# A change to a kernel

A Trainium2 kernel in raw Bass. Each change is traced through the code before it is run; then its result is given, and at the end why.

## The inputs

The reference program's inputs, by name, type and shape:

~~~text
x: float32 [4, 512, 512]
cond_2048: float32 [4, 512]
pos_BxS: int32 [4, 512]
mask_1x1xSxS_ff0: float32 [1, 1, 512, 512]
L0_cond_Wqkv: float32 [1536, 512]
L0_cond_q_bias: float32 [512]
L0_cond_v_bias: float32 [512]
L0_cond_scale_mul_log: float32 [1, 16, 1, 1]
L0_cond_Wproj: float32 [512, 512]
L0_cond_bproj: float32 [512]
L0_cond_Wada: float32 [3072, 512]
L0_cond_bada: float32 [3072]
L0_cond_Wfc1: float32 [2048, 512]
L0_cond_bfc1: float32 [2048]
L0_cond_Wfc2: float32 [512, 2048]
L0_cond_bfc2: float32 [512]
L1_cond_W_ada: float32 [1024, 512]
L1_cond_b_ada: float32 [1024]
L1_cond_Wq: float32 [512, 512]
L1_cond_Wkd: float32 [128, 512]
L1_cond_Wku: float32 [128, 128]
L1_cond_Wvu: float32 [128, 128]
L1_cond_Wo: float32 [512, 512]
L2_cond_ln1_w: float32 [512]
L2_cond_ln1_tw: float32 [512, 512]
L2_cond_ln2_w: float32 [512]
L2_cond_ln2_tw: float32 [512, 512]
L2_cond_Wq: float32 [512, 512]
L2_cond_Wk: float32 [64, 512]
L2_cond_Wv: float32 [64, 512]
L2_cond_Wo: float32 [512, 512]
L2_cond_Wg: float32 [2048, 512]
L2_cond_Wu: float32 [2048, 512]
L2_cond_Wd: float32 [512, 2048]
L3_cond_W1: float32 [8, 64, 256]
L3_cond_b1: float32 [8, 256]
L3_cond_W2: float32 [8, 256, 64]
L3_cond_b2: float32 [8, 64]
L3_cond_emb_W: float32 [512, 1024]
L3_cond_emb_b: float32 [1024]
L3_cond_ln_g: float32 [512]
L3_cond_ln_b: float32 [512]
L3_cond_out_W: float32 [512, 512]
L3_cond_out_b: float32 [512]
~~~

## The kernel

This version passes the check below. Parts that the changes do not touch are left out, as marked.

~~~python
from contextlib import ExitStack
import numpy as np
import concourse.bass as bass
from concourse import mybir
F32 = mybir.dt.float32
F32R = mybir.dt.float32r
I32 = mybir.dt.int32
ALU = mybir.AluOpType
ACT = mybir.ActivationFunctionType
AX = mybir.AxisListType
P = 128
B, T, C = 4, 512, 512
NT = T // P
NK = C // P
HID = 2048
BLK = 256
BIG = 3.0e38
COLS = 32
KB = 1024
ROOM = 72 * KB
(L0_SCALE1, L0_SHIFT1, L0_SCALE2, L0_SHIFT2, L1_SCALE, L1_SHIFT, L2_SCALE1, L2_SCALE2,
 L3_SCALE, L3_SHIFT) = range(10)
NMOD = 10
MOD_COND = (0, 1, 2, 3, 8, 9)
def f32(ap):
    return ap.bitcast(F32)
class Scope:
    def __init__(self, nc, ctx, tag):
        self.nc, self.ctx, self.tag, self.sems = nc, ctx, tag, []
    def sb(self, name, shape, dt=F32):
        return self.ctx.enter_context(self.nc.sbuf_tensor(f"{self.tag}_{name}", shape, dt))
    def room(self, R, name, shape, offset, dt=F32):
        return self.at(name, shape, dt, R.W0 + offset)
    def at(self, name, shape, dt, offset):
        return self.nc.alloc_sbuf_tensor_at(f"{self.tag}_{name}", shape, dt, offset=offset)
    def ps(self, name, shape, dt=F32):
        return self.ctx.enter_context(self.nc.psum_tensor(f"{self.tag}_{name}", shape, dt))
# ... lines 38 to 49 stand in the diff
    v.tensor_scalar(y.bitcast(I32), it, -1.0, float(magic), ALU.mult, ALU.add)
    v.drain()
def rsqrt_newton(v, y, x, a, it):
    v.tensor_tensor(a, y, y, ALU.mult)
    v.drain()
    v.scalar_tensor_tensor(a, a, -0.5, x, ALU.mult, ALU.mult)
    v.drain()
    v.scalar_tensor_tensor(y, a, 1.5, y, ALU.add, ALU.mult)
    v.drain()
def rsqrt_steps(v, *tiles):
    rsqrt_guess(v, *tiles)
    for _ in range(3):
        rsqrt_newton(v, *tiles)
def passes(hi_l, lo_l, hi_r, lo_r):
    return ((hi_l, hi_r), (hi_l, lo_r), (lo_l, hi_r))
def bcast_rows(ap, n=P):
    return bass.AP(ap.tensor, ap.offset, [[0, n]] + list(ap.ap))
def modulation_products(pe, rows, g, w, ps):
    src = rows[:, 0 if g in MOD_COND else 1]
    for k in range(NK):
        mm = pe.matmul(ps[k * COLS:(k + 1) * COLS, 0:C], src[:, k, :], w[:, k, :], start=True, stop=True)
    return mm
def modulation_sums(pe, pick, rows, ps):
    for m in range(NK):
        mm = pe.matmul(ps[:, m * B:(m + 1) * B], rows[:, m * P:(m + 1) * P], pick[:], start=True, stop=True)
    return mm
def variances(v, x, mv, eps, rms):
    if rms:
        v.tensor_tensor(x, mv[:, :, 0], mv[:, :, 0], ALU.mult)
        v.drain()
        v.scalar_tensor_tensor(x, x, eps, mv[:, :, 1], ALU.add, ALU.add)
    else:
        v.tensor_scalar_add(x, mv[:, :, 1], eps)
    v.drain()
def inverse_deviations(v, R, i, first, last, eps, rms):
    part = slice(first, last)
    tiles = (R.rs4[:, 1, part], R.rs4[:, 0, part], R.rs4[:, 2, part], R.rs4[:, 3, part].bitcast(I32))
    if i == 0:
        v.drain()
        for n in range(first, last):
            v.bn_aggr(R.mv[:, n, :], R.st6[:, n, :])
        v.drain()
    if i == 1:
        variances(v, R.rs4[:, 0, part], R.mv[:, part], eps, rms)
        rsqrt_guess(v, *tiles)
    if i in (2, 3, 4):
        rsqrt_newton(v, *tiles)
def padded_rows(pool, R, c32, c32_zero, c32_done):
    pool.memset(c32[:], 0.0).then_inc(c32_zero, 1)
    pool.wait_ge(c32_zero, 1)
    pool.tensor_copy(c32[:, 0, :, 0:B], R.sc[:])
    pool.tensor_copy(c32[:, 1, :, 0:B], R.cT[:]).then_inc(c32_done, 1)
def modulation_bias(v, R, g, ps):
    raw = ps[:, 0:NK * B].rearrange("p (m b) -> p m b", b=B)
    bias = R.mb[:, g, :, None].to_broadcast([P, NK, B])
    if g in (L0_SCALE1, L0_SCALE2, L1_SCALE, L3_SCALE):
        return v.scalar_tensor_tensor(R.M[:, g], raw, 1.0, bias, ALU.add, ALU.add)
    if g in (L2_SCALE1, L2_SCALE2):
        return v.scalar_tensor_tensor(R.M[:, g], raw, 1.0, bias, ALU.add, ALU.mult)
    return v.tensor_tensor(R.M[:, g], raw, bias, ALU.add)
GW = NK * 3 * P
QKV_AT = 4 * GW
def condition(nc, R, D, weights):
    with ExitStack() as ctx:
        S = Scope(nc, ctx, "cond")
        NL0, NW = 4, 3
        groups = list(range(NL0)) + [NMOD, NMOD + 1]
        RING = 4
        wh, wl = weights
        w = S.sb("w", [P, RING, NK, C])
        stage = S.sb("stage", [P, NW, GW])
        arow = S.sb("arow", [B, 2, C])
        brow = S.sb("brow", [B, 2, C])
        grow = S.room(R, "grow", [B, 4, C], 24 * KB)
        rows = S.sb("rows", [P, 2, C])
        pick = S.sb("pick", [P, B])
        c32 = S.sb("c32", [P, 1, NK, COLS])
        xn = S.room(R, "xn", [P, NT, C], 56 * KB)
# ... lines 128 to 148 left out
        with nc.Block() as block:
# ... lines 150 to 254 left out
            def _(v):
# ... lines 256 to 265 left out
                for i in range(5):
                    inverse_deviations(v, R, i, 0, NT, L0.eps, L0.rms)
# ... lines 268 to 302 left out
class Attn:
    def __init__(self, tag, D, NG, nk, eps, rms, scale, chunks_by_tile, masked, rope, gamma):
        self.tag, self.D, self.NG, self.nk, self.eps, self.rms = tag, D, NG, nk, eps, rms
# ... lines 306 to 323 left out
class Next:
    def __init__(self, eps, rms, scale_g, shift_g, weights, tiles, nm):
        self.eps, self.rms, self.scale_g, self.shift_g = eps, rms, scale_g, shift_g
# ... lines 327 to 333 left out
def attention(nc, R, D, L, scale_g, shift_g, nxt, fetched=()):
# ... lines 335 to 337 left out
    HD = L.D
# ... lines 339 to 348 left out
    is0, is1, is2 = L is L0, L is L1, L is L2
    NS = 2 if is2 else 3
# ... lines 351 to 353 left out
    with ExitStack() as ctx:
        S = Scope(nc, ctx, L.tag)
# ... lines 356 to 375 left out
        raw = S.room(R, "raw", [P, NT, NR, QKW], 16 * KB) if is2 else S.sb("raw", [P, NT, NR, QKW])
        if not is0:
            rawv = S.sb("rawv", [P, NT, VALL])
        SL = 2 if is0 else 4
# ... lines 380 to 387 left out
        PT = S.sb("PT", [P, 4, T]) if is2 else S.room(R, "PT", [P, 4, T], tail_at)
# ... lines 389 to 393 left out
        nmin = S.sb("nmin", [P, NP])
        ssum = S.sb("ssum", [P, NP])
        rinv = S.sb("rinv", [P, NP])
        if is2:
            stage, = fetched
        elif is1:
            stage = prob[:, 0:8].rearrange("p s t -> p (s t)").rearrange("p (r w) -> p r w", w=WCH)
        NM = nxt.nm
        if NM:
            pre_stage, pre_wh, pre_wl = nxt.tiles
            pre_hi = S.sem("pre_hi")
        else:
            pre_stage, = nxt.tiles
        pre_in = S.sem("pre_in")
        if L.masked:
            mask = S.sb("mask", [P, NT, L.width[-1]])
        beat = S.sb("beat", [P, NP])
        if is0:
            qb = S.sb("qb", [P, C])
            G = S.sb("G", [P, C])
            bG = S.sb("bG", [P, C])
            nrm = S.sb("nrm", [P, 4, 4 * 8])
            sq = xn[:].rearrange("p r c -> p (r c)").rearrange("p (t w) -> p t w", w=QKW)
        if L.rope:
            NTAB = NT if is1 else B * NT
            cosF = S.sb("cosF", [P, NTAB, HD])
            sinS = S.sb("sinS", [P, NTAB, HD]) if is1 else S.room(R, "sinS", [P, NTAB, HD], 68 * KB)
            rot = S.sb("rot", [P, NT, QKW]) if is1 else S.room(R, "rot", [P, NT, QKW], 44 * KB)
        if is1:
            ckh = S.sb("ckh", [P, T], F32R)
            ckl = S.sb("ckl", [P, T], F32R)
            farh = S.sb("farh", [P, 3, FAR], F32R)
            farl = S.sb("farl", [P, 3, FAR], F32R)
            farv = S.sb("farv", [P, 3, P])
            VF = S.sb("VF", [P, VS, 3, L.VW])
            wmod = S.room(R, "wmod", [P, 2, NK, C], 0)
            shift = S.sb("shift", [P, NK, B])
            wmod_in = [S.sem(f"wmod_in{i}") for i in range(2)]
            rows = S.room(R, "rows", [P, C], tail_at + 16 * KB)
            pick = S.sb("pick", [P, B])
            c32 = S.sb("c32", [P, 2, NK, COLS])
            c32_zero, c32_done = S.sem("c32_zero"), S.sem("c32_done")
            mod_mm, mod_done, mod_rows, mod_sum = (S.sem(n) for n in ("mod_mm", "mod_done", "mod_rows", "mod_sum"))
            GROUPS = (L2_SCALE1, L2_SCALE2, L3_SCALE, L3_SHIFT)
        psS = [S.ps(f"psS{i}", [P, 512]) for i in range(NS)]
        psT = [S.ps(f"psT{i}", [P, 512]) for i in range(2)]
        psO = [S.ps(f"psO{i}", [P, 512]) for i in range(NO)]
        psA = [S.ps(f"psA{i}", [P, 512]) for i in range(2)]
        w_in = [S.sem("w_in0"), S.sem("w_in1")]
        w_hi, w_lo, small_in = (S.sem(n) for n in ("w_hi", "w_lo", "small_in"))
        if is0:
            mask_in = S.sem("mask_in")
        xn_done, lnT_done, hf_done, hT_done = (S.sem(n) for n in ("xn_done", "lnT_done", "hf_done", "hT_done"))
        proj_done, raw_done, st_done, kst_done = (S.sem(n) for n in ("proj_done", "raw_done", "st_done", "kst_done"))
        qT_mm, kT_mm, qT_done, kT_done = (S.sem(n) for n in ("qT_mm", "kT_mm", "qT_done", "kT_done"))
        s_done, min_done, exp_done, rinv_done, p_done = (
            S.sem(n) for n in ("s_done", "min_done", "exp_done", "rinv_done", "p_done"))
        pT_mm, pT_done, pv_done, oh_done, ol_done = (
            S.sem(n) for n in ("pT_mm", "pT_done", "pv_done", "oh_done", "ol_done"))
        out_mm, out_done, g_in, xg_done = (S.sem(n) for n in ("out_mm", "out_done", "g_in", "xg_done"))
        ck_mm, ckh_done, ckl_done, v_mm, v_done = (
            S.sem(n) for n in ("ck_mm", "ckh_done", "ckl_done", "v_mm", "v_done"))
        chunks = split_chunks(WCOLS)
        WQ = C if is1 else 640
        EARLY = -(-o_wo // WCH)
        STACK_AT = (10, 11, 13, 14) if is0 else (10, 12, 13, 14)
        usual = {2: 0, 4: 1, 6: 2, 9: 3}
        PROJ_AT = {(0, s): 2 * NT + t for s, t in usual.items()}
        PROJ_AT.update({(NG - 1, s): 2 * NT + t for s, t in usual.items()})
        PROJ_AT.update({(NG - 2, 10): 2 * NT, (NG - 2, 11): 2 * NT + 1, (NG - 1, 0): NT + 2, (NG - 1, 1): NT + 3})
        V_AT = (7, 8)
        MOD_AT = (20, 22, 36, 38)
        OUT_AT = (9, 10, 11, 20) if is0 else (12, 13, 14, 15)
        NRAW = NT if is0 else NT + 3 if is1 else NT + 2
        NSMALL = 1 if is0 else 4 if is1 else 2
        PRE = 0 if is1 else NT
        FETCHED = 2 if is2 else 0
# ... lines 471 to 479 stand in the diff
            return n - (NG - 2) * GS - NORM0
        def s_bank(n):
            n = n % NTILE
            return NS - 2 if n == NTILE - 1 and NTILE % NS else n % NS
        def since(n):
            return next(d for d in range(1, NTILE) if s_bank(n - d) == s_bank(n))
        def w3(w, off, n, k):
            return w[:, off + k * n:off + (k + 1) * n]
        def jobs(n, first, more):
            hg, s = divmod(n, GS)
            todo = []
            if hg < NG:
                if is0:
                    g, x = divmod(PROJ_AT.get((hg if hg >= NG - 2 else 0, s), -1), NT)
                    if g >= 0 and (more or hg + g < NG):
                        todo.append(("proj", hg + g, x))
                if is0 and (more or hg + 1 < NG) and s in V_AT:
                    todo.append(("v", hg + 1, V_AT.index(s)))
                if not is0 and more and hg == NG - 1:
                    if 0 <= s - PROJ0 < NT:
                        todo.append(("proj", NG, s - PROJ0))
                    if 0 <= s - PROJ0 - NT < 2:
                        todo.append(("kv", NG, s - PROJ0 - NT))
                    if is1 and s - PROJ0 - NT == 2:
                        todo.append(("far", NG, 0))
            if is1 and first and n in MOD_AT:
                todo.append(("mod", 0, MOD_AT.index(n)))
            if is1 and first and n - 2 in MOD_AT:
                todo.append(("sum", 0, MOD_AT.index(n - 2)))
            if norm_step(n, more) in NORM_T:
                todo.append(("norm", 0, NORM_T.index(norm_step(n, more))))
            if more and is1 and hg == NG - 2 and s == NORM0 + NT + 2:
                todo.append(("ck", 0, 0))
            if not first and n in OUT_AT or n - NTILE in OUT_AT:
                todo.append(("out", 0, OUT_AT.index(n % NTILE)))
            if hg < NG and (more or hg < NG - 1):
                if not is0 and s == GS - 5:
                    todo += [("k", hg + 1, i) for i in range(L.nks)]
                if s >= GS - 4:
                    todo.append(("q", hg + 1, s - (GS - 4)))
                    if is0:
                        todo.append(("k", hg + 1, s - (GS - 4)))
            return todo
        START = (([] if PRE else [("norm", 0, t) for t in range(NT)]) + [("proj", 0, t) for t in range(NT)]
                 + ([("ck", 0, 0)] if is1 else [])
                 + ([("v", 0, 0), ("v", 0, 1)] + [("proj", 1, t) for t in range(NT)] if is0 else
                    [("kv", 0, 0), ("kv", 0, 1)] + ([("far", 0, 0)] if is1 else []))
                 + ([] if is0 else [("k", 0, i) for i in range(L.nks)]))
        for j in range(4):
            START += [("q", 0, j), ("k", 0, j)] if is0 else [("q", 0, j)]
        def banked(first, more, last):
            n_, out = 0, []
            for n in range(NTILE + (OUT_AT[-1] + 2 if last else 0)):
                out.append([(job, (n_ + i) % 2) for i, job in enumerate(jobs(n, first, more))])
                n_ += len(out[-1])
            return out
        def steps(first, more):
            before = [] if first else [((kind, hg - NG, x), i) for (kind, hg, x), i in banked(first, True, False)[-1]]
            for n, todo in enumerate(banked(first, more, not more)):
                m = n - LAG
                yield n, todo, before, None if (first and m < 0) or m > NTILE + CL else m
                before = todo
        with nc.Block() as block:
            @block.sync
            def _(sp):
                if is0:
                    sp.dma_start(qb[:], bcast_rows(D["q_bias"])).then_inc(small_in, 16)
                    sp.dma_start(mask[:], D["attn_bias"].rearrange("(t p) k -> p t k", p=P)).then_inc(mask_in, 16)
                elif is1:
                    sp.dma_start(mask[:], D["sparse_mask"].rearrange("(t p) k -> p t k", p=P)).then_inc(small_in, 16)
                    sp.dma_start(cosF[:], D["l1_cos"]).then_inc(small_in, 16)
                    sp.dma_start(sinS[:], D["l1_sin"]).then_inc(small_in, 16)
                    sp.dma_start(pick[:], D["pick"]).then_inc(small_in, 16)
                else:
                    sp.wait_ge(R.tab_out, 32)
                    sp.dma_start(sinS[:], D["l2_sin"]).then_inc(small_in, 16)
                    sp.dma_start(cosF[:], D["l2_cos"]).then_inc(small_in, 16)
# ... lines 557 to 586 left out
                else:
                    if is2:
# ... lines 589 to 785 left out
            def _(act):
                def norm_evacuate(bn, t, ps):
                    act.wait_ge(lnT_done, NT * bn - PRE + (t + 1))
                    for k in range(NK):
                        bias = R.zero[:] if (nxt.rms if beyond(bn) else L.rms) else mod[:, 1, k:k + 1]
# ... lines 791 to 793 left out
                def raw_copy(b, hg, t, ps, start):
# ... lines 795 to 804 left out
                    else:
                        act.activation(raw[:, t, :, 0:QW], ps[:].rearrange("p (g w) -> p g w", w=QW), ACT.Copy,
                                       scale=0.125 if is2 else 1.0).then_inc(raw_done, 1)
# ... lines 808 to 880 left out
                def exps(b, n):
                    w = L.width[n // 4 % NT]
                    act.wait_ge(min_done, b * NTILE + (n + 1))
                    src = prob[:, n % NP, :]
                    act.activation(prob[:, n % NP, 0:w], src[:, 0:w], ACT.Exp, bias=nmin[:, n % NP:n % NP + 1],
                                   scale=-1.0,
                                   accum_out=ssum[:, n % NP:n % NP + 1]).then_inc(exp_done, 1)
                def pT_copy(b, m, first):
                    u, j = divmod(m, 4)
                    w = P * L.parts[u % NT]
                    if is0 and first and m == 0:
                        act.wait_ge(R.tab_out, 32)
                    act.wait_ge(pT_mm, b * NTILE + (m + 1))
                    if not (first and u == 0):
                        act.wait_ge(pv_done, b * U + u)
                    act.activation(PT[:, j, 0:w], psT[m % 2][:, 0:w], ACT.Copy).then_inc(pT_done, 1)
                def o_copy(b, hg):
                    act.wait_ge(pv_done, b * U + (hg + 1) * NT)
                    for o in range(NO):
                        k = hg % NG * NO + o
                        bias = R.vb[:, k:k + 1] if is0 else R.zero[:]
                        act.activation(oTh[:, k, :], psO[o][:], ACT.Identity, bias=bias).then_inc(oh_done, 1)
                def batch(b, first, more):
                    for n, _, todo, m in steps(first, more):
                        copy = m is not None and m - CL < NTILE and not (first and m < CL)
                        if copy and (m - CL) % 4 > 0:
                            pT_copy(b, m - CL, first)
                        if n < NTILE:
                            exps(b, n)
                        if copy and (m - CL) % 4 == 0:
                            pT_copy(b, m - CL, first)
                        if is0 and first and 0 <= n - PIECE_AT < NPIECES:
                            o, w, i, at = PIECES[n - PIECE_AT]
                            act.wait_ge(w_in[i], 16)
                            if o == QKV_AT:
                                act.wait_ge(R.rows_out, 16)
                            act.activation(wh[:, o:o + w], late[i][:, at:at + w], ACT.Copy).then_inc(w_hi, 1)
                        if is0 and first and n == GS + LAG + 1:
                            act.wait_ge(w_lo, NPIECES)
                        if n % GS == LAG + 1 and n <= NTILE + LAG + 1 and not (first and n == LAG + 1):
                            o_copy(b, n // GS - 1)
                        for job, i in todo:
                            run(job, i, b, b + 1)
                        if not is0 and n % GS == VCP and (n // GS < NG - 1 or more and n // GS == NG - 1):
                            v_copy(b, n // GS + 1)
                def split_hi(some):
                    for i in some:
                        o, n = chunks[i]
                        if i >= FETCHED:
                            act.wait_ge(w_in[i % 2], 16 * ((i - FETCHED) // 2 + 1))
                        act.activation(wh[:, o:o + n], stage[:, i % 2, 0:n], ACT.Copy).then_inc(w_hi, 1)
                if not is0:
                    split_hi(range(EARLY) if is2 else [0])
                for n, job in enumerate(START):
                    if n == 2 and EARLY > 1 and is1:
                        split_hi([1])
                    if n == NT and not is0:
                        split_hi(range(min(EARLY, 2), len(chunks)))
                    run(job, n % 2, 0, 0, True)
                if not is0:
                    v_copy(0, 0)
                batch(0, True, True)
                with act.Fori(1, B - 1) as b:
                    batch(b, False, True)
                batch(B - 1, False, False)
                if NM:
                    act.wait_ge(pre_in, 16)
                    if is2:
                        act.wait_ge(proj_done, NRAW * B)
                        act.wait_ge(st_done, 4 * NG * B)
                    for m in range(NM):
                        act.activation(pre_wh[:, 0, m, :], pre_stage[:, 0, m, :], ACT.Copy).then_inc(pre_hi, 1)
            @block.vector
            def _(v):
                def rows_of(b):
                    return 0 if beyond(b) else b * NT
                def tile_stats(n):
                    v.bn_stats(R.st6[:, n, :], R.X[:, n, :])
# ... lines 959 to 966 stand in the diff
                    at = 0 if beyond(b) else b
                    v.tensor_copy(rows_by[:, 0, :], R.rs4[:, 1, bass.ds(at * NT, NT)])
                    if not rms:
                        v.tensor_copy(rows_by[:, 1, :], R.mv[:, bass.ds(at * NT, NT), 0])
                    v.tensor_copy(mod[:, 0, :], R.M[:, gain, :, bass.ds(at, 1)].rearrange("p k o -> p (k o)"))
                    if not rms:
                        v.tensor_copy(mod[:, 1, :], R.M[:, bias, :, bass.ds(at, 1)].rearrange("p k o -> p (k o)"))
                    v.drain()
                def rows_of(b):
                    return 0 if beyond(b) else b * NT
                def norm_rows(b, t):
                    if nxt.rms if beyond(b) else L.rms:
                        v.tensor_scalar_mul(xn[:, t % XS, :], R.X[:, rows_of(b) + t, :],
                                            rows_by[:, 0, t:t + 1]).then_inc(xn_done, 1)
                    else:
                        v.tensor_scalar(xn[:, t % XS, :], R.X[:, rows_of(b) + t, :], rows_by[:, 1, t:t + 1],
                                        rows_by[:, 0, t:t + 1], ALU.subtract, ALU.mult).then_inc(xn_done, 1)
                def norm_split(b, t, start=False):
                    tok = slice(t * P, (t + 1) * P)
                    hf = xn[:, t % XS, :].rearrange("p (k q) -> p k q", q=P)
                    if is0 and t == 0 and not start:
                        v.wait_ge(v_mm, 2 * NG * b)
                    v.wait_ge(hf_done, NT * b - PRE + (t + 1))
                    v.tensor_copy(hTh[:, :, tok], hf)
                    v.drain()
                    v.tensor_tensor(hTl[:, :, tok], hf, f32(hTh[:, :, tok]), ALU.subtract).then_inc(hT_done, 1)
                    v.drain()
                def head_view(ap, c0, n):
                    return ap[:, :, c0:c0 + n * HD].rearrange("p t (j d) -> p t j d", d=HD)
                def of_group(hg):
                    return raw[:, :, hg % NR, :]
                def qk_bias(b, hg):
                    w_hg = hg % NG
                    v.wait_ge(raw_done, NT * (b * NG + hg + 1))
                    x = of_group(hg)
                    v.tensor_tensor(x[:, :, 0:QW], x[:, :, 0:QW],
                                    qb[:, None, w_hg * P:(w_hg + 1) * P].to_broadcast([P, NT, P]), ALU.add)
                def qk_squares(hg):
                    v.drain()
                    x = of_group(hg)
                    v.tensor_tensor(sq, x, x, ALU.mult)
                if is0:
                    qk_tiles = (nrm[:, 1, :], nrm[:, 0, :], nrm[:, 2, :], nrm[:, 3, :].bitcast(I32))
                def qk_norms():
                    v.drain()
                    v.tensor_reduce(nrm[:, 0, :].rearrange("p (t j) -> p t j", j=8),
                                    sq.rearrange("p t (j d) -> p t j d", d=HD), AX.X, ALU.add)
                    v.drain()
                    v.tensor_scalar_max(nrm[:, 0, :], nrm[:, 0, :], 1e-24)
                    v.drain()
                def qk_factors(hg):
                    rsqrt_newton(v, *qk_tiles)
                    w_hg = hg % NG
                    r4 = nrm[:, 1, :].rearrange("p (t j) -> p t j", j=8)
                    v.tensor_tensor(r4[:, :, 0:4], r4[:, :, 0:4],
                                    R.smB[:, None, 4 * w_hg:4 * w_hg + 4].to_broadcast([P, NT, 4]), ALU.mult)
                def qk_scale(hg):
                    v.drain()
                    heads = head_view(of_group(hg), 0, 8)
                    r4 = nrm[:, 1, :].rearrange("p (t j) -> p t j", j=8)
                    v.tensor_tensor(heads, heads, r4[:, :, :, None].to_broadcast([P, NT, 8, HD]), ALU.mult)
                    v.drain()
                nh, h2 = QKW // HD, HD // 2
                def over_heads(b, hg, tb, c0, n):
                    bn = b + (1 if hg == NG else 0)
                    tab = slice(0, NT) if is1 else bass.ds(bn * NT, NT)
                    return tb[:, tab, c0:c0 + n][:, :, None, :].to_broadcast([P, NT, nh, n])
                def rope_half(b, hg, i):
                    if i == 0:
                        v.wait_ge(raw_done, NRAW * (b + hg // NG) + NT + 2)
                    x4, r4 = head_view(of_group(hg), 0, nh), head_view(rot, 0, nh)
                    to, src = slice(i * h2, (i + 1) * h2), slice((1 - i) * h2, (2 - i) * h2)
                    v.tensor_tensor(r4[:, :, :, to], x4[:, :, :, src], over_heads(b, hg, sinS, i * h2, h2), ALU.mult)
                def rope_cosines(b, hg, t0=0, n=NT):
                    v.drain()
                    x4 = head_view(of_group(hg), 0, nh)[:, t0:t0 + n]
                    bn = b + (1 if hg == NG else 0)
# ... lines 1044 to 1050 left out
                def stack_head(b, hg, j, start=False):
# ... lines 1052 to 1054 left out
                    if is0:
                        src = of_group(hg).rearrange("p t (s j d) -> p t s j d", s=2, d=HD)[:, :, :, j, :]
                        part = stack[:, :, j % SL].rearrange("p t s (a d) -> p t (s a) d", d=HD)
                        v.tensor_copy(part[:, :, 0:4:3, :], src)
                        v.tensor_copy(part[:, :, 2:5:2, :], src)
                        v.drain()
                        v.tensor_tensor(part[:, :, 1:6:4, :], src, f32(part[:, :, 0:4:3, :]),
                                        ALU.subtract).then_inc(st_done, 1)
                    else:
                        src = of_group(hg)[:, :, j * HD:(j + 1) * HD]
                        part = stack[:, :, j % SL, 0, :]
                        v.tensor_copy(part[:, :, 0:HD], src)
                        if is1:
                            v.tensor_copy(part[:, :, 2 * HD:3 * HD], src)
                        v.drain()
                        v.tensor_tensor(part[:, :, HD:2 * HD], src, f32(part[:, :, 0:HD]),
                                        ALU.subtract).then_inc(st_done, 1)
                def stack_k(b, hg, start=False):
                    g = b * NG + hg
                    if not start:
                        v.wait_ge(kT_mm, L.nks * g)
                    src = of_group(hg)[:, :, QW:QKW]
                    hi, lo = ([(0, 0), (0, 1)], [(0, 2)]) if is1 else ([(0, 0), (1, 1)], [(0, 1), (1, 0)])
                    for i, part in hi:
                        v.tensor_copy(kst[:, :, i, part * HD:(part + 1) * HD], src)
                    v.drain()
                    for i, part in lo:
                        op = v.tensor_tensor(kst[:, :, i, part * HD:(part + 1) * HD], src,
                                             f32(kst[:, :, 0, 0:HD]), ALU.subtract)
                    op.then_inc(kst_done, 1)
                def run(job, i, b, bn, bo):
                    kind, hg, x = job
                    g = b * NG + hg
                    if kind == "sum":
                        v.wait_ge(mod_sum, x + 1)
                        modulation_bias(v, R, GROUPS[x], psA[i]).then_inc(mod_done, 1)
                        if GROUPS[x] == L3_SHIFT:
                            gain, bias = (R.gb[:, n, :, None].to_broadcast([P, NK, B]) for n in range(2))
                            v.drain()
                            v.tensor_tensor(shift[:], R.M[:, L3_SCALE], bias, ALU.mult)
                            v.drain()
                            v.tensor_tensor(R.M[:, L3_SHIFT], R.M[:, L3_SHIFT], shift[:], ALU.add)
                            v.tensor_tensor(R.M[:, L3_SCALE], R.M[:, L3_SCALE], gain, ALU.mult)
                    elif kind == "ck":
                        v.wait_ge(ckh_done, bn + 1)
                        far3 = psA[i][:, HALFB:HALFB + 3 * P].rearrange("p (q c) -> p q c", c=P)[:, :, 0:HALFB]
                        glob = psA[i][:, None, 0:NG_KEYS * HALFB:HALFB].to_broadcast([P, 3, NG_KEYS])
                        v.tensor_tensor(farl[:, :, 0:NG_KEYS], glob, f32(farh[:, :, 0:NG_KEYS]), ALU.subtract)
                        v.tensor_tensor(farl[:, :, NG_KEYS:FAR], far3, f32(farh[:, :, NG_KEYS:FAR]), ALU.subtract)
                        v.tensor_tensor(ckl[:], psA[i][:], f32(ckh[:]), ALU.subtract).then_inc(ckl_done, 1)
                    elif kind == "out":
                        residual(bo, x, psA[i])
                def minima(b, n, first):
                    qt = n // 4 % NT
                    w = L.width[qt]
                    v.wait_ge(s_done, b * NTILE + (n + 1))
                    if not (first and n < NP):
                        v.wait_ge(pT_mm, b * NTILE + (n - NP + 1))
                    other = mask[:, qt, 0:w] if L.masked else R.zero[:, 0:1].to_broadcast([P, w])
                    v.memset(beat[:, n % NP:n % NP + 1], 0.0)
                    v.tensor_tensor_reduce(prob[:, n % NP, 0:w], psS[s_bank(n)][:, 0:w], other,
                                           -L.scale, BIG, ALU.add, ALU.min,
                                           nmin[:, n % NP:n % NP + 1]).then_inc(min_done, 1)
                def inverse_sums(b, u):
                    v.wait_ge(exp_done, b * NTILE + (4 * u + 4))
                    s0 = 4 * u % NP
                    v.reciprocal(rinv[:, s0:s0 + 4], ssum[:, s0:s0 + 4]).then_inc(rinv_done, 1)
                def o_rest(b, hg):
                    for o in range(NO):
                        k = hg % NG * NO + o
                        v.wait_ge(oh_done, b * NG * NO + (hg * NO + o + 1))
                        bias = R.vb[:, k:k + 1] if is0 else R.zero[:]
                        v.scalar_tensor_tensor(oTl[:, k, :], psO[o][:], bias, f32(oTh[:, k, :]), ALU.add,
                                               ALU.subtract).then_inc(ol_done, 1)
                def residual(bo, t, ps):
                    v.wait_ge(out_mm, NT * bo + (t + 1))
                    x = R.X[:, bo * NT + t, :]
                    if is0:
                        if t == 0:
                            v.wait_ge(xg_done, bo + 1)
                        v.tensor_tensor(xn[:, t % XS, :], ps[:], G[:], ALU.mult)
                        v.drain()
                        v.tensor_tensor(x, x, xn[:, t % XS, :], ALU.add).then_inc(out_done, 1)
                    else:
                        v.tensor_tensor(x, ps[:], x, ALU.add).then_inc(out_done, 1)
                def prepare(b, s, hg):
                    if is0:
                        p = s - (2 if hg == NG else 0)
                        if p == 1:
                            qk_bias(b, hg)
                        if p == 2:
# ... lines 1146 to 1159 stand in the diff
                            rope_half(b, hg, s - 1)
                        if s in (3, 4):
                            rope_cosines(b, hg, 2 * (s - 3), 2)
                        if s in (5, 6):
                            rope_add(hg, 2 * (s - 5), 2)
                        if s == 7:
                            stack_k(b, hg)
                    elif is2:
                        if s == 6:
                            rope_half(b, hg, 0)
                            rope_half(b, hg, 1)
                        if s == 7:
                            rope_cosines(b, hg)
                        if s == 9:
                            rope_add(hg)
                        if s == 10:
                            stack_k(b, hg)
                    else:
                        first_half, second_half, cos, add = (6, 7, 8, 9) if hg == NG else (1, 3, 5, 7)
                        if s == first_half:
                            rope_half(b, hg, 0)
                        if s == second_half:
                            rope_half(b, hg, 1)
                        if s == cos:
                            rope_cosines(b, hg)
                        if s == add:
                            rope_add(hg)
                        if s == 10:
                            stack_k(b, hg)
                    if s in (STACK_AT):
                        stack_head(b, hg, STACK_AT.index(s))
                def batch(b, first, more):
                    for n, _, todo, m in steps(first, more):
                        hg, s = divmod(n, GS)
                        if n < NTILE:
                            minima(b, n, first)
                        if n % 4 == 0 and n <= NTILE and not (first and n == 0):
                            inverse_sums(b, n // 4 - 1)
                        if hg < NG and (more or hg < NG - 1):
                            prepare(b, s, hg + 1)
                        if is0 and first and 0 <= n - PIECE_AT - 1 < NPIECES:
                            o, w, i, at = PIECES[n - PIECE_AT - 1]
                            v.wait_ge(w_hi, n - PIECE_AT)
                            v.tensor_tensor(wl[:, o:o + w], late[i][:, at:at + w], f32(wh[:, o:o + w]),
                                            ALU.subtract).then_inc(w_lo, 1)
                        if is0 and first and n == FIRST_AT:
                            v.wait_ge(R.x_in, 16 * (B - 1))
                        if first:
                            statistics(n - FIRST_AT, FIRST_TILE, B * NT, L.eps, L.rms)
# ... lines 1209 to 1215 stand in the diff
                        if x + 1 in NORM_T:
                            norm_rows(bn, NORM_T.index(x + 1))
                        if s == LAG + 2 and n <= NTILE + LAG + 2 and not (first and n == LAG + 2):
                            o_rest(b, hg - 1)
                        if NM and n == NTILE + LAG + 2:
                            for m in range(NM):
                                v.wait_ge(pre_hi, m + 1)
                                v.tensor_tensor(pre_wl[:, 0, m, :], pre_stage[:, 0, m, :], f32(pre_wh[:, 0, m, :]),
                                                ALU.subtract)
                        for job, i in todo:
                            run(job, i, b, b + 1, b - 1 if n <= NTILE else b)
                    v.drain()
                if is0:
                    v.wait_ge(small_in, 16 * NSMALL)
                if is1:
                    v.wait_ge(small_in, 16 * NSMALL)
                    for t in range(NT):
                        tile_stats(t)
                    for i in range(5):
                        inverse_deviations(v, R, i, 0, NT, L.eps, L.rms)
                    norm_factors(0)
                    norm_rows(0, 0)
                    norm_rows(0, 1)
                def split_lo(some):
                    for i in some:
                        o, n = chunks[i]
                        v.wait_ge(w_hi, i + 1)
                        v.tensor_tensor(wl[:, o:o + n], stage[:, i % 2, 0:n], f32(wh[:, o:o + n]),
                                        ALU.subtract).then_inc(w_lo, 1)
                if is2:
                    split_lo(range(len(chunks)))
                    v.wait_ge(small_in, 16 * NSMALL)
                elif is1:
                    split_lo([0])
                    for n in range(NT):
                        if n == 2 and EARLY > 1:
                            split_lo([1])
                        norm_split(0, n, True)
                        if n + 2 < NT:
                            norm_rows(0, n + 2)
                    split_lo(range(min(EARLY, 2), len(chunks)))
                banks = {job: n % 2 for n, job in enumerate(START)}
                if is1:
                    run(("ck", 0, 0), banks[("ck", 0, 0)], 0, 0, 0)
                if is0:
                    qk_bias(0, 0)
                    qk_squares(0)
                    qk_norms()
                    rsqrt_guess(v, *qk_tiles)
                    rsqrt_newton(v, *qk_tiles)
                    rsqrt_newton(v, *qk_tiles)
                    qk_factors(0)
                    qk_scale(0)
                else:
                    rope_half(0, 0, 0)
                    rope_half(0, 0, 1)
                    rope_cosines(0, 0)
                    rope_add(0)
                    stack_k(0, 0, True)
                    for i in range(L.nks):
                        run(("k", 0, i), banks[("k", 0, i)], 0, 0, 0)
                for j in range(4):
                    stack_head(0, 0, j, True)
                    if is0:
                        run(("k", 0, j), banks[("k", 0, j)], 0, 0, 0)
                if is0:
                    v.wait_ge(mask_in, 16)
                batch(0, True, True)
                with v.Fori(1, B - 1) as b:
                    batch(b, False, True)
                batch(B - 1, False, False)
            @block.gpsimd
            def _(pool):
                if is1:
                    padded_rows(pool, R, c32, c32_zero, c32_done)
                def batch(b):
                    for u in range(U):
# ... lines 1293 to 1337 left out
def mlp(nc, R, D, tag, swiglu, eps, scale_g, shift_g, weights):
# ... lines 1339 to 1342 left out
    with ExitStack() as ctx:
        S = Scope(nc, ctx, tag)
# ... lines 1345 to 1379 left out
        with nc.Block() as block:
# ... lines 1381 to 1539 left out
            def _(v):
# ... lines 1541 to 1545 left out
                def norm_scales():
# ... lines 1547 to 1550 left out
                    variances(v, rs4[:, 0, late], mv[:, late], eps, swiglu)
# ... lines 1552 to 1658 left out
def experts(nc, R, D):
# ... lines 1660 to 1666 left out
    with ExitStack() as ctx:
        S = Scope(nc, ctx, "l3")
# ... lines 1669 to 1700 left out
        def shared(first, last):
            seq = [] if first else [("z", k) for k in range(NK)]
            for e in range(HALF, E):
                seq += [] if first else [("o", e - HALF)]
                seq += [] if last else [("x", i) for i in X_AT.get(e, ())]
# ... lines 1706 to 1708 left out
        with nc.Block() as block:
# ... lines 1710 to 1724 left out
            def _(pe):
# ... lines 1726 to 1782 left out
                def batch(b, first, last, par):
                    banks = shared(first, last)
                    ring[:] = [(xT_done, b * E + (E - 1)), (xT_done, b * E + E)]
                    for e in range(E):
                        if e + 1 < E:
                            up(b, e + 1, par)
                        elif not last:
# ... lines 1790 to 1793 left out
                        if e >= HALF:
                            if not first:
                                out_projection(b - 1, e - HALF, banks["o", e - HALF])
                            if not last:
                                if e == min(X_AT):
                                    pe.wait_ge(xs_done, NT * (b + 2))
                                for i in X_AT.get(e, ()):
# ... lines 1801 to 1818 left out
            def _(act):
# ... lines 1820 to 1844 left out
                def batch(b, first, last, par):
                    banks = shared(first, last)
                    for e in range(E):
                        if e + 1 < E:
                            hidden(b, e + 1, first)
                        elif not last:
# ... lines 1851 to 1858 left out
                        if not last:
                            for i in X_AT.get(e, ()):
# ... lines 1861 to 1874 left out
            def _(v):
# ... lines 1876 to 1922 left out
                def batch(b, first, last):
                    banks = shared(first, last)
                    for e in range(E):
                        if e + 1 < E:
                            hidden_hi(b, e + 1, first)
                        elif not last:
# ... lines 1929 to 1938 left out
                        if 1 <= e <= NT and not last:
# ... lines 1940 to 1975 left out
        R = Scope(nc, ctx, "res")
        R.X = R.sb("X", [P, B * NT, C])
        R.ident = R.sb("ident", [P, P])
        R.identr = R.sb("identr", [P, P], F32R)
        R.M = R.sb("M", [P, NMOD, NK, B])
        R.cT = R.sb("cT", [P, NK, B])
        R.sc = R.sb("sc", [P, NK, B])
        R.mb = R.sb("mb", [P, NMOD, NK])
        R.gb = R.sb("gb", [P, 2, NK])
        R.smB = R.sb("smB", [P, 16])
        R.vb = R.sb("vb", [P, NK])
        R.zero = R.sb("zero", [P, 1])
        R.hTh = R.sb("hTh", [P, NK, T], F32R)
        R.hTl = R.sb("hTl", [P, NK, T], F32R)
        R.st6 = R.sb("st6", [P, B * NT, 6])
        R.mv = R.sb("mv", [P, B * NT, 2])
        R.rs4 = R.sb("rs4", [P, 4, B * NT])
        R.sb("W", [P, ROOM // 4])
        R.W0 = nc.sbuf_base - ROOM
        R.x_in, R.tab_out, R.rows_out = (R.sem(n) for n in ("x_in", "tab_out", "rows_out"))
# ... lines 1996 to 2091 left out
~~~

## The check

Each version is built for the chip and then run in the instruction-level simulator with its race detector on. The run must end, and the outputs must be finite and agree with the reference within bounds. A version can fail by a data race, a semaphore race, a deadlock, NaN or inf, wrong values, a read of memory that it has not written, or a refusal by the build. The simulator fills memory that was never written with NaN and refuses most reads of bytes that still belong to an earlier tile.

## Change 1, to the kernel above

~~~diff
--- before.py
+++ after.py
@@ -38,12 +38,16 @@
     def sem(self, name):
         self.sems.append(self.ctx.enter_context(self.nc.semaphore(f"{self.tag}_{name}")))
         return self.sems[-1]
+    def runs(self):
+        nums = sorted(s.num for s in self.sems)
+        firsts = [n for n in nums if n - 1 not in nums]
+        return [(n, next(m for m in range(n, nums[-1] + 2) if m not in nums)) for n in firsts]
     def close(self):
         with self.nc.Block() as block:
             @block.sync
             def _(sp):
-                for s in self.sems:
-                    sp.sem_clear(s)
+                for first, after in self.runs():
+                    sp.sem_clear(range(first, after))
 def rsqrt_guess(v, y, x, a, it, magic=0x5F3759DF):
     v.tensor_scalar(it, x.bitcast(I32), 1, None, ALU.logical_shift_right)
     v.drain()
@@ -471,9 +475,10 @@
         PIECES = [(3 * GW + o, GW // 2, 0, o) for o in (0, GW // 2)] + [(QKV_AT + o, C, 1, o) for o in range(0, NK * C, C)]
         PIECE_AT, NPIECES = 4, len(PIECES) if is0 else len(chunks)
         FIRST_TILE = (B - 1) * NT if is2 else NT
-        FIRST_AT = NT * NT + 1 if is2 else 2
+        FIRST_AT = NT * NT + 2 if is2 else 2
         LAST_TILE = (B - 1) * NT
-        LAST_AT = 12 if is0 else 10 if is1 else 9
+        LAST_AT = 14 if is0 else 10 if is1 else 6
+        SMALL_AT = {0: (0,), 1: (1,), 4: (2,), 5: (3, 4)}
         def norm_step(n, more):
             if is2 and not more:
                 return n - GS - 11
@@ -959,8 +964,8 @@
                 def statistics(i, first, last, eps, rms):
                     if 0 <= i < last - first:
                         tile_stats(first + i)
-                    else:
-                        inverse_deviations(v, R, i - (last - first), first, last, eps, rms)
+                    for part in SMALL_AT.get(i - (last - first), ()):
+                        inverse_deviations(v, R, part, first, last, eps, rms)
                 def norm_factors(b):
                     rms, gain, bias = ((nxt.rms, nxt.scale_g, nxt.shift_g) if beyond(b) else
                                        (L.rms, scale_g, shift_g))
@@ -1146,14 +1151,13 @@
                             qk_squares(hg)
                         if p == 3:
                             qk_norms()
-                        if p == 4:
+                        if s == 6:
                             rsqrt_guess(v, *qk_tiles)
                             rsqrt_newton(v, *qk_tiles)
-                        if p == 5:
+                        if s == 7:
                             rsqrt_newton(v, *qk_tiles)
-                        if p == 6:
                             qk_factors(hg)
-                        if p == 7:
+                        if s == 9:
                             qk_scale(hg)
                     elif is2 and hg < NG:
                         if s in (1, 2):
@@ -1209,7 +1213,7 @@
                         if not more:
                             statistics(n - LAST_AT, 0, LAST_TILE, nxt.eps, nxt.rms)
                         bn, x = b + 1 if more else B, norm_step(n, more)
-                        if x == -2:
+                        if x == -1:
                             norm_factors(bn)
                         if x - 2 in NORM_T:
                             norm_split(bn, NORM_T.index(x - 2))
~~~

### Trace

1. Hunks in order.
   - `Scope.runs` and `close`: one `sem_clear(range(first, after))` per run of consecutive semaphore numbers.
   - `FIRST_AT` for is2 goes 17 to 18. `LAST_AT` becomes 14 / 10 / 6 (was 12 / 10 / 9). `SMALL_AT` is new.
   - `statistics`: parts of `inverse_deviations` follow `SMALL_AT`; touches `R.st6`, `R.mv`, `R.rs4`.
   - is0 `prepare`: guess at s 6, Newton and factors at s 7, scale at s 9; touches `nrm`, `raw`.
   - `norm_factors` moves from x == -2 to x == -1; touches `rows_by`, `mod`.

2. `runs`. For numbers 5, 6, 7, 10: firsts are 5 and 10. The `next` from 5 gives 8, and from 10 it searches up to `nums[-1] + 1` = 11 and gives 11. The ranges are [5, 8) and [10, 11): exactly the old set, with no foreign semaphore. The clear stays in the same sync block, so its order against waits is unaltered. Closed.

3. `SMALL_AT`. Are all five parts run once and in order? Offset 0 runs part 0 (aggregate), 1 runs part 1 (variance and guess), 4 runs part 2, 5 runs parts 3 and 4. That is three Newton steps, as before. Negative offsets give `()`. Each Newton ends in `v.drain()`, and its tiles are columns of `R.rs4` that nothing else rewrites in the gap. Closed.

4. First-batch deadlines. is0 and is1: tiles 4..15 at n = 2..13, parts at 14, 15, 18, 19. is2: `FIRST_TILE` is 12, tiles 12..15 at n = 18..21, parts at 22, 23, 26, 27. Those four tiles belong to batch 3, first needed by the norm inside batch 2. Is n = 27 reached? For is2, each group has four query heads; a stack row holding hi and lo halves indicates HD 64, so 256 of the 512 query columns per group and NG = 2, and with GS = 16 NTILE is 32. Reached.

5. Last-batch deadlines. is0: tiles at 14..25, parts at 26, 27, 30, 31. With 16 heads of 32, NG is 4, so x = n - 32 - NORM0, and x == -1 is n = 31 + NORM0. `statistics` stands before `norm_factors` in the step, so even n = 31 is in time. is1: parts at 22, 23, 26, 27, also early. is2: tiles at 6..17, parts at 18, 19, 22, 23; x = n - 27, so `norm_factors` runs at n = 26. Closed.

6. `norm_factors` one step later. In a step it precedes `norm_split` and `norm_rows`, and ends in `v.drain()`. The first `norm_rows` is at x = NORM_T[0] - 1. If NORM_T starts at 0, that is x = -1, after the factors in the same step. NORM_T is left out; a start at 0 fits the old code but is not shown.

7. is0 query and key norms. For hg < NG, p = s: bias 1, squares 2, norms 3, guess plus Newton 6, Newton plus factors 7, scale 9. For hg == NG, p = s - 2: norms at s = 5, still before 6. Newton count is 1 + 1 + 1 (inside `qk_factors`) in both. `qk_scale` opens and closes with a drain, and `stack_head` begins at s = 10. `sq` aliases `xn`, but it is consumed at `qk_norms`, which did not move. Closed.

8. Does `tile_stats` read `R.X` after `residual` has written it? Batch 2's residuals run in batch 3 at `OUT_AT`, tiles 8..11.
   - is0: residuals at n = 9, 10, 11, 20; stats of tile 11 at n = 25. Drains in `prepare` and the `inverse_sums` wait at 24 lie between.
   - is1: residuals at 12..15, stats at 18..21, unchanged.
   - is2: residuals at 12, 13, 14, 15; stats now at 14, 15, 16, 17 (before: 17, 18, 19, 20). Program order is right, so the values are not plainly stale. The ordering needs care, because the Trainium skill's Vector page says program order alone does not make a same-engine read-after-write safe, although it reports that one intervening op removed the stale read on silicon.

9. is2 tile by tile in the last batch. `prepare` runs only while `hg < NG - 1`, so only for n < 16; `stack_head` drains at n = 10, 12, 13, 14, and jobs run at the end of a step.
   - Tile 8: written at 12, drained at 13, read at 14. Ordered.
   - Tile 9: written at 13, drained at 14 in `prepare`, read at 15 (`statistics` follows `prepare`). Ordered.
   - Tile 10: written at the end of 14, after that step's drain; read at 16. `inverse_sums(b, 3)` at n = 16 waits `exp_done` for exp 15, which waits `min_done` of minima 15, issued after the residual. Ordered by that chain, given the FIFO engine.
   - Tile 11: written at the end of 15, read at 17.

10. What orders tile 11? Vector instructions from the residual at 15 to the stats at 17: minima 16, `inverse_sums(b, 3)`, stats of tile 10, minima 17. No `v.drain()` among them: `prepare` is off for hg = 1, the norm steps start at n = 26, and the batch's own drain is after its loop. The wait at 16 reaches back to minima 15, which precedes this residual. Minima 17 waits `s_done` for score 17; with NS = 2 its bank was last read by minima 15, again before the residual. `out_done` from this residual would free its `psA` bank, but no later job takes a bank by step 17. So the printed lines give no completion edge.

11. Did the old timing have one? Tile 11 was read at n = 20, where `inverse_sums(b, 4)` waits exp 19, hence minima 19, after the residual. So the old code was ordered by semaphore and the move from 9 to 6 removes that edge. Elsewhere dependent Vector operations are separated by `v.drain()` or such waits, `residual` in is0 included. The PE lines are left out, so a tighter wait there cannot be excluded.

12. Weighing. The clears, the Newton spacing, the is0 schedule and the deadlines close. The one loose access is is2's `bn_stats` of `R.X` tile 11 at n = 17, two steps after `residual` writes it, with neither drain nor completed semaphore chain between. The intervening operations make the true values likely to be right, so a failure would come from the race detector. Forecast: a data race on `R.X` in the last batch of layer 2, held with moderate confidence.

Verdict before the run: it fails with a data race (chance of passing: 39 in 100).

### Result

The version failed with a data race.

~~~text
RaceCondition: Single-core race (core 0)
READ(res_X) without proper synchronization with prior op WRITE(res_X) which is DVE instruction #3754, but this READ is only synchronized with DVE instructions through #3751.
Prior Instruction I-22165 : DVE TensorTensor wait:S[l2a_out_mm]>=10 out=[dt.float32@res_X_set+4608:[[8192, 128], [1, 512]]] in=[dt.float32@l2a_psA0_set:[[512, 128], [1, 512]], dt.float32@res_X_set+4608:[[8192, 128], [1, 512]]] op=AluOpType.add  update:S[l2a_out_done]++1
Current Instruction I-22170 : DVE BNStats out=[dt.float32@res_st6_set+54:[[96, 128], [1, 6]]] in=[dt.float32@res_X_set+4608:[[8192, 128], [1, 512]]] 
~~~

## Trying a fix

The message is about tile 9 (4608 / 512; `out_mm` >= 10 gives batch 2, t = 1), which step 9 called ordered. `steps` yields `todo, before`, and the Vector loop unpacks `n, _, todo, m`: it runs the jobs of the previous step. So `OUT_AT` 12..15 puts the residuals of tiles 8..11 at the ends of steps 13..16. `LAST_AT` = 6 reads those tiles at 14..17, one step later. Step 14's `stack_head` drain covers tile 8 but precedes residual 9; tiles 10 and 11 have no later drain, and `inverse_sums` at 16 reaches back only to minima 15. A repair must complete each residual before its `bn_stats`. A drain before these four reads does that and keeps 6; returning to 9 would give up the earlier statistics.

~~~diff
--- before.py
+++ after.py
@@ -1212,4 +1212,6 @@
                             statistics(n - FIRST_AT, FIRST_TILE, B * NT, L.eps, L.rms)
                         if not more:
+                            if is2 and LAST_TILE - NT <= n - LAST_AT < LAST_TILE:
+                                v.drain()
                             statistics(n - LAST_AT, 0, LAST_TILE, nxt.eps, nxt.rms)
                         bn, x = b + 1 if more else B, norm_step(n, more)
~~~

At steps 14 to 17 the drain stands after the residual of the step before and directly ahead of the `bn_stats` that reads its tile, so all four pairs are ordered. It waits on no other engine, so it adds no deadlock, and no count or memory changes. Parts at 18, 19, 22 and 23 still precede `norm_factors` at 26. The remaining risk is a fault later in layer 2 or beyond, which the race hid; it looks small. Chance of passing: 88 in 100.

The patched version passed the check.

The run confirms that a drain before these reads closes the race, and the check then meets no second fault; the patched version was not run on a chip. The patch cures it and keeps `LAST_AT` at 6. Tile 8 was already drained, so its drain adds unneeded order. A drain after `residual` in its non-is0 branch is another place. The `stack_head` drain at n = 14 and `norm_factors` at n = 26 rest on `GS` and `NG`, whose lines are left out.

## Why change 1 failed

The rule is that a Vector instruction, here a `bn_stats`, needs a drain or a completed semaphore chain between it and the earlier Vector write that it reads; program order alone does not supply one.

Under the old `LAST_AT` of 9 tile 9 was read at 18, after `inverse_sums` at 16 had waited for exp 15 and so for minima 15, which follows the residual.

On a chip likely only the checker objects: the Vector skill page measured that one intervening Vector operation removes the stale read, and two stand here. Not run.

The trace in hindsight. The outcome and the changed line were right, the tile was wrong. Steps 10 to 12 decided it. Step 8, is2 "residuals at 12, 13, 14, 15": they are at 13, 14, 15, 16; its is0 list is 10, 11, 12, 21 and is1 13..16. Step 9, "Tile 8: written at 12, drained at 13": written at 13, drained at 14, still ordered. "Tile 9: written at 13": written at 14, after that step's drain. "Tile 10: written at the end of 14": at 15, after minima 15, so that wait does not cover it. Step 9, "Tile 11: written at the end of 15", and step 10, "the residual at 15": at 16, so only minima 17 intervenes. Step 12, "The one loose access" and "two steps after": tiles 9, 10 and 11 lack a printed edge, each read one step after its write. GS and NG were inferred, NORM_T and the PE waits left out.

To carry over. When a read is moved earlier on the Vector queue, take the write's step from the tuple that loop actually unpacks, then look for a drain or completed semaphore chain after the write and before the read.
